# A change to a kernel

A Trainium2 kernel in raw Bass. Each change is traced through the code before it is run; then its result is given, and at the end why.

## The inputs

The reference program's inputs, by name, type and shape:

~~~text
L0_attn_x: float32 [8, 512, 128]
L0_attn_input_norm_w: float32 [128]
L0_attn_ffn_norm_w: float32 [128]
L0_attn_in_proj_W: float32 [128, 512]
L0_attn_conv_W: float32 [4, 1, 256]
L0_attn_conv_b: float32 [256]
L0_attn_dt_W: float32 [256, 256]
L0_attn_dt_b: float32 [256]
L0_attn_B_W: float32 [256, 64]
L0_attn_C_W: float32 [256, 64]
L0_attn_A_log: float32 [64]
L0_attn_out_proj_W: float32 [256, 128]
L0_attn_gate_W: float32 [128, 256]
L0_attn_up_W: float32 [128, 256]
L0_attn_down_W: float32 [256, 128]
L0_ffn_k0: bool [256, 512]
L0_ffn_k1: bool [512, 512]
L0_ffn_k2: bool [512, 128]
L0_ffn_s0: float32 []
L0_ffn_s1: float32 []
L0_ffn_s2: float32 []
~~~

## The kernel

This version passes the check below. Parts that the changes do not touch are left out, as marked.

~~~python
from contextlib import ExitStack
import concourse.bass as bass
from concourse import mybir
F32 = mybir.dt.float32
BF16 = mybir.dt.bfloat16
U8 = mybir.dt.uint8
ALU = mybir.AluOpType
ACT = mybir.ActivationFunctionType
P = 128
EPS = 1e-5
DT_MIN, DT_MAX = 0.001, 0.1
def mamba_and_binary_mlp_block(nc: bass.Bass, x, norm_w, ffn_w, in_w, conv_w, conv_b, dt_w, dt_b, b_w, c_w,
                               a_log, out_w, gate_w, up_w, down_w, k0, k1, k2, s0, s1, s2, out):
    B, T, D = x.shape
    E = in_w.shape[1] // 2
    N = a_log.shape[0]
    I = gate_w.shape[1]
    H1, H2 = k0.shape[1], k1.shape[1]
    EH = E // P
    IH = I // P
    NJ = T // P
    NP = 3
    Q = B // 2
    TAPS = conv_w.shape[0]
    PAD_L = (TAPS - 1) // 2
    TPAD = T + TAPS - 1
    assert D == P and 2 * N == P and T % P == 0
    TC = 16
    NC = T // TC
    HALF = B // 2
    HQ = Q // 2
    HROW = P // 2
    UROWS = NP * NP * HALF
    assert UROWS <= HROW
    QE = Q * E
    SELF = QE // 2
    RING = 4
    STEPS = 2 * TC
    LAG = 3
    TS = 4
    NDEC = 3
    NACC = 3
    BTS = STEPS // TS
    CYCLE = 3
    assert TS == NJ and CYCLE * BTS % NDEC == 0 and CYCLE * STEPS % NACC == 0
    TG = STEPS
    NG = T // TG
    BODIES = T // STEPS
    GT = TG // TC
    GTOK = GT * P
    u_stage = nc.dram_tensor("u_stage", (2, NP, HALF, T, E), BF16, kind="Internal").ap()
    dt_stage = nc.dram_tensor("dt_stage", (2, T // TS, Q, TS, E), F32, kind="Internal").ap()
    b_stage = nc.dram_tensor("b_stage", (NP, B, T, 2 * N), BF16, kind="Internal").ap()
    with ExitStack() as ctx:
        def sb(name, shape, dt=F32):
            return ctx.enter_context(nc.sbuf_tensor(name, shape, dt))
        def sem(name):
            return ctx.enter_context(nc.semaphore(name))
        ps = ctx.enter_context(nc.psum_tensor("ps", [P, 8, 512], F32))
        ident = sb("ident", [P, P])
        zero_w = sb("zero_w", [P, P])
        mhalf = sb("mhalf", [P, NJ])
        w_out = sb("w_out", [P, EH, D])
        w_gate = sb("w_gate", [P, I])
        w_up = sb("w_up", [P, I])
        w_down = sb("w_down", [P, IH, D])
# ... lines 67 to 87 left out
        def settle(eng):
            eng.wait_ge(weights, NWEIGHTS)
        def wait_all(eng, waits):
            settle(eng)
            for s, v in waits:
                if not (isinstance(v, int) and v <= 0):
                    eng.wait_ge(s, v)
        c1 = ctx.enter_context(ExitStack())
        x_tok = c1.enter_context(nc.sbuf_tensor("x_tok", [P, B, NJ, D], F32))
        w_in = c1.enter_context(nc.sbuf_tensor("w_in", [P, 2 * E], F32))
        w_tap = c1.enter_context(nc.sbuf_tensor("w_tap", [P, TAPS, E], F32))
        w_dt = c1.enter_context(nc.sbuf_tensor("w_dt", [P, EH, E], F32))
        cb_raw = c1.enter_context(nc.sbuf_tensor("cb_raw", [P, EH, 2, N], F32))
        w_cb = c1.enter_context(nc.sbuf_tensor("w_cb", [P, EH, 2, P], F32))
        dtb_bc = c1.enter_context(nc.sbuf_tensor("dtb_bc", [P, E], F32))
        with ExitStack() as c0:
            conv_bc = c0.enter_context(nc.sbuf_tensor("conv_bc", [P, TAPS, E], F32))
            with nc.Block() as block:
# ... lines 106 to 110 left out
                loads = [
# ... lines 112 to 115 left out
                    (w_out[:], out_w.rearrange("(h p) d -> p h d", p=P)),
                    (w_gate[:], gate_w), (w_up[:], up_w), (w_down[:], down_w.rearrange("(h p) d -> p h d", p=P)),
                    (fw_col[:], ffn_w.unsqueeze(1)),
                    (a_col[0:P:2, 0:1], a_log.unsqueeze(1)), (a_col[1:P:2, 0:1], a_log.unsqueeze(1)),
# ... lines 120 to 122 left out
                NFIRST = 16 * len(first_loads)
                NWEIGHTS = 16 * len(loads)
# ... lines 125 to 127 left out
                def _(sp):
                    sp.dma_start(x_rows[:, 0:2], tokens_in[:, 0:2]).then_inc(x_first_loaded, 16)
                    for dst, src in first_loads:
                        sp.dma_start(dst, src, allow_slow_non_contiguous=True).then_inc(first_weights, 16)
                @block.gpsimd
                def _(pool):
                    nc.gpsimd.memset(ident[:], 0.0).then_inc(const_zero, 1)
                    nc.gpsimd.memset(zero_w[:], 0.0)
                    nc.gpsimd.memset(mhalf[:], -0.5)
                    nc.gpsimd.memset(eps_t[:], EPS)
                    nc.gpsimd.memset(inv_d[:], 1.0 / D)
                    pool.wait_ge(const_zero, 1)
                    nc.gpsimd.affine_select(out=ident[:], in_=ident[:], compare_op=ALU.not_equal, fill=1.0, base=0,
                                            pattern=[[-1, P]], channel_multiplier=1).then_inc(const_done, 1)
                @block.vector
                def _(dve):
                    dve.wait_ge(first_weights, NFIRST)
                    for k in range(TAPS):
                        tap = nc.vector.tensor_tensor(w_tap[:, k, :], w_in[:, 0:E], conv_bc[:, k, :], ALU.mult)
                    tap.then_inc(taps_ready, 1)
        with c1:
            def pb(name, shape, dt=F32):
                return c1.enter_context(nc.sbuf_tensor(name, shape, dt))
# ... lines 151 to 169 left out
            S = {n: sem(n) for n in names.split()}
            STORES = 3
            def batches(eng, slot, filling=None):
                def run(q, bb):
                    def at(stage, d):
                        sq, sbb = q + (bb + d) // 2, (bb + d) % 2
                        if not isinstance(q, int) or 0 <= sq * 2 + sbb < B:
                            stage(sq, sbb)
                    slot(at)
# ... lines 179 to 187 left out
            def after(eng, name, n, per=1, back=0):
                if isinstance(n, int) and n - back < 0:
                    return
                eng.wait_ge(S[name], (n - back + 1) * per)
            NRM, BT, XC, DTT, CB, XCT = 0, 1, 2, 4, 6, 6
            with nc.Block() as block:
                @block.sync
                def _(sp):
                    for dst, src in loads:
                        sp.dma_start(dst, src, allow_slow_non_contiguous=True).then_inc(weights, 16)
                    sp.dma_start(x_rows[:, 2:B], tokens_in[:, 2:B]).then_inc(x_rest_loaded, 16)
                    def store(q, bb):
# ... lines 200 to 220 left out
                def _(pool):
# ... lines 222 to 241 left out
                    def log_err(q, bb):
                        n = q * 2 + bb
                        after(pool, "p_ready", n)
                        after(pool, "dt0_ready", n, back=1)
                        nc.gpsimd.tensor_tensor(soft[:, 2], soft[:, 2], soft[:, 1], ALU.subtract
                                                ).then_inc(S["log_err_ready"], 1)
                    def first_rest(q, bb):
                        n = q * 2 + bb
                        after(pool, "u_hi_ready", n)
                        after(pool, "u_split", n, back=1)
                        nc.gpsimd.tensor_tensor(u_rest[:], u_tok[:], u_parts[:, bb, 0], ALU.subtract
                                                ).then_inc(S["u_r1_ready"], 1)
                    def second_rest(q, bb):
                        n = q * 2 + bb
                        after(pool, "u_mid_ready", n)
                        nc.gpsimd.tensor_tensor(u_parts[:, bb, 2], u_rest[:], u_parts[:, bb, 1], ALU.subtract
                                                ).then_inc(S["u_split"], 1)
                    def slot(at):
                        at(norms, 1)
                        at(first_rest, -2)
                        at(log_err, -1)
                        at(second_rest, -2)
                    def prepare_scan():
                        pool.wait_ge(weights, NWEIGHTS)
                        for bb in range(2):
                            for kind in range(2):
                                m = nc.gpsimd.tensor_copy(w_cb[:, :, bb, (bb + kind) % 2:P:2], cb_raw[:, :, kind])
                        m.then_inc(S["cb_placed"], 1)
                        nc.gpsimd.memset(b_rows[:, 0], 0.0)
                    batches(pool, slot, prepare_scan)
                @block.tensor
                def _(pe):
                    pe.wait_ge(const_done, 1)
                    pe.wait_ge(taps_ready, 1)
                    def transpose_normed(q, bb):
                        n = q * 2 + bb
                        after(pe, "normed_ready", n)
                        after(pe, "z_ready", n, back=1)
                        for j in range(NJ):
                            m = nc.tensor.transpose(ps[:, NRM, j * P:(j + 1) * P], normed[:, bb, j], ident[:])
                        m.then_inc(S["normed_t_ready"], 1)
                    def project(q, bb):
# ... lines 284 to 286 left out
                        for h in range(EH):
                            for k in range(TAPS):
                                m = nc.tensor.matmul(ps[:, XC + h, :], w_tap[:, k, h * P:(h + 1) * P],
                                                     n_feat[:, bb, k:k + T], start=(k == 0), stop=(k == TAPS - 1))
                            m.then_inc(S["xc_proj_ready"], 1)
                        after(pe, "b_copied", n, back=1)
                        for h in range(EH):
                            m = nc.tensor.matmul(ps[:, NRM + h, :], w_in[:, E + h * P:E + (h + 1) * P],
                                                 n_feat[:, bb, PAD_L:PAD_L + T], start=True, stop=True)
                        m.then_inc(S["z_proj_ready"], 1)
                    def dt_products(q, bb):
                        n = q * 2 + bb
                        if isinstance(n, int) and n == 0:
                            pe.wait_ge(weights, NWEIGHTS)
                        after(pe, "xc_ready", n)
                        after(pe, "v_ready", n, back=1)
                        for j in range(NJ):
                            for h in range(EH):
                                m = nc.tensor.matmul(ps[:, DTT + j // 2, (j % 2) * E:(j % 2 + 1) * E],
                                                     xc_feat[:, bb, h, j:T:NJ], w_dt[:, h, :],
                                                     start=(h == 0), stop=(h == EH - 1))
                        m.then_inc(S["tok_proj_ready"], 1)
                    def bc_products(q, bb):
# ... lines 310 to 313 left out
                        for h in range(EH):
                            m = nc.tensor.matmul(ps[:, CB, :], w_cb[:, h, bb, :], xc_feat[:, bb, h, :],
                                                 start=(h == 0), stop=(h == EH - 1))
                        m.then_inc(S["c_proj_ready"], 1)
                        after(pe, "z_ready", n)
                        after(pe, "c_ready", n)
                        for j in range(NJ):
                            m = nc.tensor.transpose(
                                ps[:, BT, j * P:(j + 1) * P],
                                cb_feat[:, bb, bass.ds(q, 1), j:T:NJ].rearrange("n o t -> n (o t)"), ident[:])
                        m.then_inc(S["b_proj_ready"], 1)
                        for j in range(NJ):
                            for h in range(EH):
                                m = nc.tensor.transpose(
                                    ps[:, XCT + j // 2, (j % 2) * E + h * P:(j % 2) * E + (h + 1) * P],
                                    xc_feat[:, bb, h, j:T:NJ], ident[:])
                        m.then_inc(S["xc_t_ready"], 1)
                    def slot(at):
                        at(dt_products, -1)
                        at(transpose_normed, 0)
                        at(bc_products, -1)
                        at(project, 0)
# ... lines 336 to 340 left out
                    def normed_to_sbuf(q, bb):
                        n = q * 2 + bb
                        after(act, "normed_t_ready", n)
                        after(act, "z_proj_ready", n, back=2)
                        nc.scalar.activation(
                            n_feat[:, bb, PAD_L:PAD_L + T].rearrange("d (p j) -> d p j", j=NJ),
                            ps[:, NRM, :].rearrange("d (j p) -> d p j", j=NJ), ACT.Copy, scale=nw_col[:, 0:1]
                        ).then_inc(S["n_feat_ready"], 1)
                    def silus(q, bb):
                        n = q * 2 + bb
                        after(act, "xc_t_ready", n, back=2)
                        for h in range(EH):
                            act.wait_ge(S["xc_proj_ready"], n * EH + h + 1)
                            m = nc.scalar.activation(xc_feat[:, bb, h, :], ps[:, XC + h, :], ACT.Silu,
                                                     bias=cb_col[:, h:h + 1])
                        m.then_inc(S["xc_ready"], 1)
                        after(act, "z_proj_ready", n)
                        m = nc.scalar.activation(silu_z[:, :, bass.ds(n, 1), :].rearrange("p h o t -> p h (o t)"),
                                                 ps[:, NRM:NRM + EH, :], ACT.Silu)
                        m.then_inc(S["z_ready"], 1)
                    def c_to_sbuf(q, bb):
                        n = q * 2 + bb
                        after(act, "c_proj_ready", n)
                        nc.scalar.copy(cb_feat[:, bb, bass.ds(q, 1), :].rearrange("p o t -> p (o t)"),
                                       ps[:, CB, :]).then_inc(S["c_ready"], 1)
                    def dt_exp(q, bb):
                        n = q * 2 + bb
                        after(act, "v_ready", n)
                        nc.scalar.activation(soft[:, 0], soft[:, 0], ACT.Exp).then_inc(S["exp_ready"], 1)
                    def dt_log(q, bb):
                        n = q * 2 + bb
                        after(act, "p_ready", n)
                        nc.scalar.activation(soft[:, 0], soft[:, 1], ACT.Ln, bias=1.0).then_inc(S["ln_ready"], 1)
                    def first_parts(q, bb):
                        n = q * 2 + bb
                        if not (isinstance(q, int) and q == 0):
                            act.wait_ge(S[f"parts_stored{bb}"], q * (16 * STORES))
                        for kind, tok, parts, ready in (("u", u_tok, u_parts, "u_ready"),
                                                        ("b", b_tok, b_parts, "b_copied")):
                            after(act, ready, n)
                            nc.scalar.copy(half(kind, parts, bb, 0), tok[:]).then_inc(S[kind + "_hi_ready"], 1)
                    def half(kind, parts, bb, i):
                        return parts[:, bb, i, :, bb:P:2] if kind == "b" else parts[:, bb, i]
                    def second_parts(q, bb):
                        n = q * 2 + bb
                        for kind, rest, parts in (("u", u_rest, u_parts), ("b", b_rest, b_parts)):
                            after(act, kind + "_r1_ready", n)
                            nc.scalar.copy(half(kind, parts, bb, 1), rest[:]).then_inc(S[kind + "_mid_ready"], 1)
                    def slot(at):
                        at(first_parts, -2)
                        at(normed_to_sbuf, 0)
                        at(c_to_sbuf, -1)
                        at(dt_exp, -1)
                        at(second_parts, -2)
                        at(dt_log, -1)
                        at(silus, 0)
                    batches(act, slot)
                @block.vector
                def _(dve):
# ... lines 400 to 413 left out
                    def token_tile(n, j):
                        return x_tok[:, bass.ds(n, 1), j].rearrange("p o d -> p (o d)")
                    def normalize(q, bb):
                        n = q * 2 + bb
                        after(dve, "rms_ready", n)
                        after(dve, "normed_t_ready", n, back=2)
                        for j in range(NJ):
                            m = nc.vector.tensor_scalar(normed[:, bb, j], token_tile(n, j), mean_var[:, bb, j, 0:1],
                                                        nrm[:, 5, j:j + 1], ALU.subtract, ALU.mult)
                        m.then_inc(S["normed_ready"], 1)
                    def dt_bias(q, bb):
                        n = q * 2 + bb
                        after(dve, "tok_proj_ready", n)
                        if isinstance(n, int) and n == 0:
                            dve.wait_ge(weights, NWEIGHTS)
                        after(dve, "dt0_ready", n, back=1)
                        nc.vector.tensor_tensor(soft[:, 0],
                                                ps[:, DTT:DTT + 2, :].rearrange("p a (c e) -> p (a c) e", c=2),
                                                dtb_bc[:].unsqueeze(1).broadcast_to([P, NJ, E]), ALU.add
                                                ).then_inc(S["v_ready"], 1)
                    def b_to_sbuf(q, bb):
                        n = q * 2 + bb
                        after(dve, "b_proj_ready", n)
                        after(dve, "b_r1_ready", n, back=1)
                        nc.vector.tensor_copy(b_tok[:], ps[:, BT, :].rearrange("p (j n) -> p j n", j=NJ)[:, :, 1 - bb:P:2]
                                              ).then_inc(S["b_copied"], 1)
                    def exp_to_p(q, bb):
                        n = q * 2 + bb
                        after(dve, "exp_ready", n)
                        after(dve, "log_err_ready", n, back=1)
                        nc.vector.tensor_scalar(soft[:, 1], soft[:, 0], 1.0, None, ALU.min).then_inc(S["w1_step"], 1)
                        dve.wait_ge(S["w1_step"], n + 1)
                        nc.vector.tensor_scalar(soft[:, 2], soft[:, 1], 1.0, -1.0, ALU.add, ALU.add
                                                ).then_inc(S["p_ready"], 1)
# ... lines 448 to 465 left out
                    def first_rests(q, bb):
                        n = q * 2 + bb
                        after(dve, "b_hi_ready", n)
                        after(dve, "b_split", n, back=1)
                        nc.vector.tensor_tensor(b_rest[:], b_tok[:], b_parts[:, bb, 0, :, bb:P:2], ALU.subtract
                                                ).then_inc(S["b_r1_ready"], 1)
                    def second_rests(q, bb):
                        n = q * 2 + bb
                        after(dve, "b_mid_ready", n)
                        nc.vector.tensor_tensor(b_parts[:, bb, 2, :, bb:P:2], b_rest[:],
                                                b_parts[:, bb, 1, :, bb:P:2], ALU.subtract
                                                ).then_inc(S["b_split"], 1)
                    def slot(at):
                        at(moments, 1)
                        at(first_rests, -2)
                        at(dt_bias, -1)
                        at(normalize, 1)
                        at(b_to_sbuf, -1)
                        at(exp_to_p, -1)
                        at(second_rests, -2)
                        at(dt_and_u, -1)
                    def prepare_scan():
                        dve.wait_ge(const_done, 1)
                        for bb in range(2):
                            nc.vector.tensor_reduce(parity[:, bb:bb + 1], ident[:, bb:P:2], mybir.AxisListType.X, ALU.add)
                        nc.vector.memset(c_cols[:], 0.0)
                        nc.vector.memset(b_rows[:, 1], 0.0)
                    batches(dve, slot, prepare_scan)
        with ExitStack() as c2:
            def pb(name, shape, dt=F32):
                return c2.enter_context(nc.sbuf_tensor(name, shape, dt))
# ... lines 497 to 534 left out
            G = {n: sem(n) for n in names.split()}
            K_STATS, K_MOMENTS, K_RSTD_SUM, K_RSTD, K_SHIFT, K_XN, K_XN_T, K_XN_FEAT = -7, -6, -5, -4, -2, 0, 2, 3
            K_Y_T, K_GATED, K_OUT, K_X1, K_SQUARE, K_RRMS_SUM, K_RRMS, K_BASE, K_N2 = 6, (7, 8), 9, 11, 12, 13, 15, 18, 17
            K_N2_T, K_N2_FEAT = 19, 20
            K_GATE, K_GATE_TANH, K_SILU, K_UP, K_HID = 22, 24, (25, 26), (30, 32), 33
            K_H1, K_H1_RELU = (7, 11), ((9, 10), (13,))
            K_H2, K_H2_RELU = (14, 24), ((22, 23), (32,))
            K_LAST, K_RESULT = 33, 38
            H2_STEPS, LAST_STEPS = 8, 5
            def finish_groups(finish, i, k):
                if not (isinstance(i, int) and i < 2):
                    finish(i - 2, STEPS + k)
                if not (isinstance(i, int) and i < 1):
                    finish(i - 1, k)
                if not (isinstance(i, int) and i >= NG):
                    finish(i, k - STEPS)
            def finish_last(finish):
                for k in range(STEPS):
                    finish_groups(finish, BODIES, k)
                for k in range(STEPS, K_RESULT + 1):
                    finish(NG - 1, k)
            def after(eng, name, g, per=1, back=0):
                if isinstance(g, int) and g - back < 0:
                    return
                eng.wait_ge(G[name], (g - back + 1) * per)
            def columns(ap, part, steps):
                n = ap.shape[-1] // len(steps)
                return ap[:, part * n:(part + 1) * n]
            def share(items, part, parts):
                return items[part * len(items) // parts:(part + 1) * len(items) // parts]
# ... lines 565 to 575 left out
            contracted = sem("contracted")
            y_kept = sem("y_kept")
            c_placed = sem("c_placed")
            SELFP, FA, ACCP, YP, FB = 0, 2, 3, 6, 7
            LOADS = 2
            def chunks(eng, body):
                for i in range(3):
                    for k in range(STEPS):
                        body(i, k, i, 0)
                with eng.Fori(1, (BODIES - 1) // CYCLE) as r:
                    for m in range(CYCLE):
                        for k in range(STEPS):
                            body(r * CYCLE + m, k, m, r)
                for k in range(STEPS):
                    body(BODIES - 1, k, (BODIES - 1) % CYCLE, (BODIES - 1) // CYCLE)
            def acc_bank(m, k):
                return ACCP + (m * STEPS + k) % NACC
            def dec_slot(m, k):
                return (m * BTS + k // TS) % NDEC
            def dec_loads(m, r, k):
                return r * (CYCLE * BTS // NDEC) + (m * BTS + k // TS) // NDEC + 1
            def known(t):
                return isinstance(t, int)
            def wait_step(eng, s, t):
                if known(t) and t < 0:
                    return
                eng.wait_ge(s, t + 1)
            with nc.Block() as block:
                @block.sync
                def _(sp):
                    def load_dt(c, slot, waits):
                        wait_all(sp, waits)
                        for bb in range(2):
                            sp.dma_start(decay[bb:P:2, slot].rearrange("n q t e -> n (q t e)"),
                                         dt_stage[bb, bass.ds(c, 1)].rearrange("c q t e -> c (q t e)")
                                         .broadcast_to([N, Q * TS * E])
                                         ).then_inc(dt_loaded[slot], 16)
                    def load_u(t, cb, waits):
                        wait_all(sp, waits)
                        for f in range(2):
                            r0 = f * HROW
                            sp.dma_start(moving[r0:r0 + UROWS, cb].rearrange("r t e -> r (t e)"),
                                         u_stage[f, :, :, bass.ds(t, TC), :].rearrange("i b t e -> (i b) (t e)")
                                         .unsqueeze(0).broadcast_to([NP, NP * HALF, TC * E])
                                         ).then_inc(chunk_loaded[cb], 16)
                    def load_b(t, cb, batch):
                        for b in batch:
                            r0 = (b // HALF) * HROW
                            sp.dma_start(b_rows[r0 + b % HALF:r0 + UROWS:HALF, cb, (b // 2) % HQ]
                                         .rearrange("r t n -> r (t n)"),
                                         b_stage[:, b, bass.ds(t, TC), :].rearrange("j t n -> j (t n)")
                                         .unsqueeze(1).broadcast_to([NP, NP, TC * P])
                                         ).then_inc(b_loaded[cb], 16)
                    load_dt(0, 0, [])
                    load_u(0, 0, [])
                    load_b(0, 0, range(B))
                    load_dt(1, 1, [])
                    load_dt(2, 2, [])
                    load_u(TC, 1, [])
                    load_b(TC, 1, range(B))
                    for dst, src in ((k0_raw, k0), (k1_raw, k1), (k2_raw, k2)):
                        sp.dma_start(dst[:], src.rearrange("(h p) f -> p h f", p=P)).then_inc(bin_loaded, 16)
                    def load_tokens(g):
                        if not (known(g) and g == 0):
                            wait_all(sp, [(G["f_base"], g)])
                        for j in range(GT):
                            sp.dma_start(x_in[:, j, :], x[:, bass.ds(g * TG + j * TC, TC), :]
                                         ).then_inc(G["f_x_loaded"], 16)
                    def store(g):
                        wait_all(sp, [(G["f_result"], g + 1)])
                        for j in range(GT):
                            sp.dma_start(out[:, bass.ds(g * TG + j * TC, TC), :], result[:, j, :]
                                         ).then_inc(G["f_stored"], 16)
                    def body(i, m, last=False):
                        t0 = i * STEPS
                        def next_dt(kc, waiting=True):
                            if last and kc + 2 >= BTS:
                                return
                            used = t0 + kc * TS
                            load_dt(i * BTS + kc + 2, (m * BTS + kc + 2) % NDEC,
                                    [(self_state[1], used)] if waiting else [])
                        first = known(i) and i == 0
                        if not first:
                            load_u(t0 + TC, 1, [(acc_state, t0 + 1)])
                            load_b(t0 + TC, 1, range(0, 2))
                        next_dt(1)
                        if not first:
                            load_b(t0 + TC, 1, range(2, 5))
                        if not (known(i) and i < 2):
                            store(i - 2)
                        wait_all(sp, [(self_state[1], t0 + 2 * TS)])
                        if not first:
                            load_b(t0 + TC, 1, range(5, B))
                        next_dt(2, False)
                        next_dt(3)
                        next_dt(4)
                        if not last:
                            load_u(t0 + STEPS, 0, [(acc_state, t0 + TC + 1)])
                            load_b(t0 + STEPS, 0, range(0, 2))
                        next_dt(5)
                        load_tokens(i)
                        if not last:
                            load_b(t0 + STEPS, 0, range(2, 5))
                        next_dt(6)
                        if not last:
                            load_b(t0 + STEPS, 0, range(5, B))
                        next_dt(7)
                        next_dt(8)
                    for i in range(3):
                        body(i, i)
                    with sp.Fori(1, (BODIES - 1) // CYCLE) as r:
                        for m in range(CYCLE):
                            body(r * CYCLE + m, m)
                    body(BODIES - 1, (BODIES - 1) % CYCLE, True)
                    store(NG - 2)
                    store(NG - 1)
                    sp.wait_ge(G["f_stored"], 16 * GT * NG)
                @block.gpsimd
                def _(pool):
                    def decay_self(i, k, m):
                        t = i * STEPS + k
                        if k % 2 == 0:
                            pool.wait_ge(decay_ready, i * (STEPS // 2) + k // 2 + 1)
                        if known(t) and t == 0:
                            pool.wait_ge(start_zeroed, 1)
                        for p in range(HQ):
                            wait_step(pool, self_state[p], t - 1)
                            nc.gpsimd.tensor_tensor(decayed[:, p], decay[:, dec_slot(m, k), p, k % TS, :],
                                                    state[:, (k - 1) % RING, p * E:(p + 1) * E], ALU.mult
                                                    ).then_inc(self_decayed[p], 1)
                    def finish(g, k):
                        if k == K_RSTD_SUM:
                            after(pool, "f_mv_ready", g)
                            after(pool, "f_xn_ready", g, back=1)
                            nc.gpsimd.tensor_tensor(f_nrm[:, 0], f_mv[:, :, 1], eps_t[:, 0:GT], ALU.add
                                                    ).then_inc(G["f_rstd_sum"], 1)
                        if k == K_RSTD:
                            after(pool, "f_rstd_sum", g)
                            nc.gpsimd.tensor_tensor(f_nrm[:, 1], f_nrm[:, 0], mhalf[:, 0:GT], ALU.pow
                                                    ).then_inc(G["f_rstd_ready"], 1)
                        if k == K_RRMS_SUM:
                            after(pool, "f_sumsq_ready", g)
                            after(pool, "f_n2_ready", g, back=1)
                            nc.gpsimd.tensor_tensor(f_nrm[:, 2], sumsq[:], inv_d[:, 0:GT], ALU.mult
                                                    ).then_inc(G["f_mean_square"], 1)
                            after(pool, "f_mean_square", g)
                            nc.gpsimd.tensor_tensor(f_nrm[:, 2], f_nrm[:, 2], eps_t[:, 0:GT], ALU.add
                                                    ).then_inc(G["f_rrms_sum"], 1)
                        if k == K_RRMS:
                            after(pool, "f_rrms_sum", g)
                            nc.gpsimd.tensor_tensor(f_nrm[:, 3], f_nrm[:, 2], mhalf[:, 0:GT], ALU.pow
                                                    ).then_inc(G["f_rrms_ready"], 1)
                        if k == K_BASE:
                            after(pool, "f_x1_ready", g)
                            after(pool, "f_result", g, back=1)
                            nc.gpsimd.tensor_tensor(base[:], x_in[:], x1[:], ALU.add).then_inc(G["f_base"], 1)
                    def step(i, k, m, r):
                        decay_self(i, k, m)
                        finish_groups(finish, i, k)
                    chunks(pool, step)
                    finish_last(finish)
                @block.tensor
                def _(pe):
                    for f in range(NACC):
                        for h in range(2):
                            m = nc.tensor.matmul(ps[:, ACCP + f, h * E:(h + 1) * E], zero_w[:, :], w_gate[:, 0:E],
                                                 start=(h == 0), stop=(h == 1), skip_group_check=True)
                    m.then_inc(acc_state, 1)
                    def rows(f):
                        return slice(f * HROW, f * HROW + UROWS)
                    def acc_matmul(m, k, p):
                        cb, kk = (k // TC) % 2, k % TC
                        return nc.tensor.matmul(ps[:, acc_bank(m, k), p * E:(p + 1) * E],
                                                b_rows[rows(1), cb, p, kk, :], moving[rows(1), cb, kk, :],
                                                start=False, stop=False, skip_group_check=True)
                    def self_matmul(k, p):
                        cb, kk = (k // TC) % 2, k % TC
                        return nc.tensor.matmul(ps[:, SELFP + k % 2, p * E:(p + 1) * E], b_rows[rows(0), cb, p, kk, :],
                                                moving[rows(0), cb, kk, :], start=True, stop=True)
                    def wait_chunk(i, k):
                        cb, kk = (k // TC) % 2, k % TC
                        if kk == 0:
                            pe.wait_ge(chunk_loaded[cb], (i + k // STEPS + 1) * (16 * LOADS))
                            pe.wait_ge(b_loaded[cb], (i + k // STEPS + 1) * (16 * B))
                    def self_first():
                        wait_chunk(0, 0)
                        for p in range(HQ):
                            m = self_matmul(0, p)
                        m.then_inc(self_input, 1)
                    def products(i, k, m):
                        t = i * STEPS + k
                        ahead = not (known(t) and t + 1 >= T)
                        if ahead:
                            wait_chunk(i, k + 1)
                            wait_step(pe, self_state[1], t - 1)
                        wait_step(pe, acc_decayed, t)
                        for p in range(HQ):
                            acc = acc_matmul(m, k, p)
                            if p == HQ - 1:
                                acc.then_inc(acc_state, 1)
                            if ahead:
                                own = self_matmul(k + 1, p)
                                if p == HQ - 1:
                                    own.then_inc(self_input, 1)
                    def contract(i, k):
                        t = i * STEPS + k
                        if known(t) and t < 0:
                            return
                        cb, kk = (k // TC) % 2, k % TC
                        if kk == 0:
                            chunk = i * 2 + k // TC
                            pe.wait_ge(c_placed, chunk + 1)
                            if not (known(chunk) and chunk < 1):
                                pe.wait_ge(y_kept, chunk)
                        wait_step(pe, self_state[1], t)
                        wait_step(pe, acc_copied, t)
                        for q in range(Q):
                            m = nc.tensor.matmul(ps[q * 32:(q + 1) * 32, YP, 0:E],
                                                 c_cols[:, cb, q, kk * 2 * TC:(kk + 1) * 2 * TC],
                                                 state[:, k % RING, q * E:(q + 1) * E],
                                                 start=(kk == 0), stop=(kk == TC - 1))
                        m.then_inc(contracted, 1)
                    def step(i, k, m, r):
                        if known(i) and i == 0 and k == 0:
                            self_first()
                        products(i, k, m)
                        contract(i, k - LAG)
                        finish_groups(finish, i, k)
                    def finish(g, k):
                        if k == K_XN_T:
                            after(pe, "f_xn_ready", g)
                            after(pe, "f_hid_ready", g, back=1)
                            for j in range(GT):
                                m = nc.tensor.transpose(ps[:, FA, j * P:(j + 1) * P], xn[:, j], ident[:])
                            m.then_inc(G["f_xn_t_ready"], 1)
                        if k == K_Y_T:
                            pe.wait_ge(y_kept, (g + 1) * GT)
                            after(pe, "f_xn_feat_ready", g)
                            for h in range(EH):
                                for j in range(GT):
                                    m = nc.tensor.transpose(ps[:, FA, (h * GT + j) * P:(h * GT + j + 1) * P],
                                                            y_tok[:, j, h * P:(h + 1) * P], ident[:])
                            m.then_inc(G["f_y_t_ready"], 1)
                        j = k - K_OUT
                        if 0 <= j < GT:
                            if j == 0:
                                after(pe, "f_gated_ready", g)
                            for h in range(EH):
                                m = nc.tensor.matmul(ps[:, FA, j * P:(j + 1) * P], gated[:, h, j * P:(j + 1) * P],
                                                     w_out[:, h, :], start=(h == 0), stop=(h == EH - 1))
                            if j == GT - 1:
                                m.then_inc(G["f_proj_ready"], 1)
                        for r in range(2):
                            c = k - K_H1[r]
                            if 0 <= c < 2:
                                if c == 0 and r == 0 and known(g) and g == 0:
                                    pe.wait_ge(bin_ready, 3)
                                if c == 0 and r == 0:
                                    after(pe, "f_xn_feat_ready", g)
                                    after(pe, "f_result", g, back=1)
                                elif c == 0:
                                    pe.wait_ge(G["f_h1_ready"], g * 2 + r)
                                f = (2 * r + c) * P
                                m = nc.tensor.matmul(ps[:, FB, c * GTOK:(c + 1) * GTOK], w0[:, f:f + P], xn_feat[:],
                                                     start=True, stop=True)
                                if c == 1:
                                    m.then_inc(G["f_h1_proj"], 1)
                        if k == K_N2_T:
                            after(pe, "f_n2_ready", g)
                            for j in range(GT):
                                m = nc.tensor.transpose(ps[:, FA, j * P:(j + 1) * P], n2[:, j], ident[:])
                            m.then_inc(G["f_n2_t_ready"], 1)
                        h = k - K_GATE
                        if 0 <= h < IH:
                            if h == 0:
                                after(pe, "f_n2_feat_ready", g)
                            m = nc.tensor.matmul(ps[:, FA, h * GTOK:(h + 1) * GTOK], w_gate[:, h * P:(h + 1) * P],
                                                 n2_feat[:], start=True, stop=True)
                            if h == IH - 1:
                                m.then_inc(G["f_gate_ready"], 1)
                        if k in K_UP:
                            h = K_UP.index(k)
                            if h == 0:
                                after(pe, "f_silu_ready", g)
                            m = nc.tensor.matmul(ps[:, FA, h * GTOK:(h + 1) * GTOK], w_up[:, h * P:(h + 1) * P],
                                                 n2_feat[:], start=True, stop=True)
                            if h == IH - 1:
                                m.then_inc(G["f_up_ready"], 1)
                        for r in range(2):
                            part = k - K_H2[r]
                            if 0 <= part < H2_STEPS:
                                if part == 0 and r == 0:
                                    after(pe, "f_h1_ready", g, per=2)
                                elif part == 0:
                                    pe.wait_ge(G["f_h2_ready"], g * 2 + r)
                                for c, n in share([(c, n) for c in range(2) for n in range(H1 // P)], part, H2_STEPS):
                                    f = (2 * r + c) * P
                                    m = nc.tensor.matmul(ps[:, FB, c * GTOK:(c + 1) * GTOK], w1[:, n, f:f + P],
                                                         h1[:, n, :], start=(n == 0), stop=(n == H1 // P - 1))
                                if part == H2_STEPS - 1:
                                    m.then_inc(G["f_h2_proj"], 1)
                        part = k - K_LAST
                        if 0 <= part < LAST_STEPS:
                            if part == 0:
                                after(pe, "f_h2_ready", g, per=2)
                            if part == 1:
                                after(pe, "f_hid_ready", g)
                            terms = ([(h2[:, c], w2[:, c, :]) for c in range(H2 // P)]
                                     + [(gate[:, h], w_down[:, h, :]) for h in range(IH)])
                            for j, c in share([(j, c) for j in range(GT) for c in range(len(terms))], part, LAST_STEPS):
                                m = nc.tensor.matmul(ps[:, FB, j * P:(j + 1) * P], terms[c][0][:, j * P:(j + 1) * P],
                                                     terms[c][1], start=(c == 0), stop=(c == len(terms) - 1))
                            if part == LAST_STEPS - 1:
                                m.then_inc(G["f_sum_ready"], 1)
                    chunks(pe, step)
                    for k in range(LAG):
                        contract(BODIES - 1, STEPS - LAG + k)
                    finish_last(finish)
                @block.scalar
                def _(act):
                    act.wait_ge(weights, NWEIGHTS)
                    nc.scalar.activation(a_col[:, 1:2], a_col[:, 0:1], ACT.Exp).then_inc(a_exp, 1)
                    act.wait_ge(a_exp, 1)
                    nc.scalar.mul(a_col[:, 2:3], a_col[:, 1:2], -1.0).then_inc(a_ready, 1)
                    act.wait_ge(a_ready, 1)
                    def exp_decay(i, k, m, r):
                        t = i * STEPS + k
                        if known(t) and t >= T:
                            return
                        slot, ts = dec_slot(m, k), k % TS
                        if ts == 0:
                            act.wait_ge(dt_loaded[slot], dec_loads(m, r, k) * (16 * 2))
                        pair = decay[:, slot, :, ts:ts + 2, :].rearrange("p q t e -> p q (t e)")
                        nc.scalar.activation(pair, pair, ACT.Exp, scale=a_col[:, 2:3]).then_inc(decay_ready, 1)
                    def place_c(chunk, cb):
                        for bb in range(2):
                            m = nc.scalar.mul(
                                c_cols[:, cb, :, bb * TC:bb * TC + (TC - 1) * (2 * TC + 1) + 1:2 * TC + 1],
                                cb_feat[:, bb, :, bass.ds(chunk * TC, TC)], parity[:, bb:bb + 1])
                        m.then_inc(c_placed, 1)
                    def copy_state(i, k, m):
                        t = i * STEPS + k
                        if known(t) and t < 0:
                            return
                        act.wait_ge(acc_state, t + 2)
                        if not (known(t) and t == T - 1):
                            wait_step(act, acc_decayed, t + 1)
                        wait_step(act, contracted, t - RING)
                        nc.scalar.copy(state[:, k % RING, SELF:QE], ps[:, acc_bank(m, k), :]).then_inc(acc_copied, 1)
                    def step(i, k, m, r):
                        if known(i) and i == 0 and k == 0:
                            exp_decay(0, 0, 0, 0)
                        if k % 2 == 0:
                            exp_decay(i, k + 2, m, r)
                            copy_state(i, k - 2, m)
                            copy_state(i, k - 1, m)
                        if known(i) and i == 0 and k == 4:
                            place_c(1, 1)
                        chunk = i * 2 + k // TC
                        if k % TC == LAG + 8 and not (known(i) and i == 0 and k < TC or known(chunk) and chunk == NC - 1):
                            place_c(chunk + 1, (k // TC + 1) % 2)
                        finish_groups(finish, i, k)
                    def finish(g, k):
                        if k == K_XN:
                            after(act, "f_shift_ready", g)
                            act.wait_ge(G["f_x_loaded"], (g + 1) * (16 * GT))
                            after(act, "f_x1_ready", g, back=1)
                            for j in range(GT):
                                m = nc.scalar.activation(xn[:, j], x_in[:, j], ACT.Identity, bias=f_nrm[:, 4, j:j + 1],
                                                         scale=f_nrm[:, 1, j:j + 1])
                            m.then_inc(G["f_xn_ready"], 1)
                        if k == K_N2:
                            after(act, "f_rrms_ready", g)
                            after(act, "f_n2_t_ready", g, back=1)
                            for j in range(GT):
                                m = nc.scalar.activation(n2[:, j], x1[:, j], ACT.Copy, scale=f_nrm[:, 3, j:j + 1])
                            m.then_inc(G["f_n2_ready"], 1)
                        if k == K_SQUARE:
                            after(act, "f_x1_ready", g)
                            after(act, "f_rrms_ready", g, back=1)
                            for j in range(GT):
                                m = nc.scalar.activation(square[:, j], x1[:, j], ACT.Square, accum_out=sumsq[:, j:j + 1])
                            m.then_inc(G["f_sumsq_ready"], 1)
                        if k == K_GATE_TANH:
                            after(act, "f_gate_ready", g)
                            after(act, "f_sum_ready", g, back=1)
                            nc.scalar.activation(gate[:].rearrange("p h t -> p (h t)"), ps[:, FA, :], ACT.Tanh,
                                                 scale=0.5).then_inc(G["f_gate_tanh_ready"], 1)
                    place_c(0, 0)
                    chunks(act, step)
                    copy_state(BODIES - 1, STEPS - 2, (BODIES - 1) % CYCLE)
                    copy_state(BODIES - 1, STEPS - 1, (BODIES - 1) % CYCLE)
                    finish_last(finish)
                @block.vector
                def _(dve):
                    nc.vector.memset(state[:, RING - 1, 0:SELF], 0.0).then_inc(start_zeroed, 1)
                    def step(i, k, m, r):
                        t = i * STEPS + k
                        if k % 2 == 0:
                            dve.wait_ge(decay_ready, i * (STEPS // 2) + k // 2 + 1)
                        dve.wait_ge(acc_state, t + 1)
                        wait_step(dve, acc_copied, t - NACC)
                        nc.vector.tensor_tensor(ps[:, acc_bank(m, k), :].rearrange("p (q e) -> p q e", q=HQ),
                                                decay[:, dec_slot(m, k), HQ:Q, k % TS, :],
                                                ps[:, acc_bank(m, k - 1), :].rearrange("p (q e) -> p q e", q=HQ), ALU.mult
                                                ).then_inc(acc_decayed, 1)
                        chunk = i * 2 + k // TC
                        if k % TC == LAG and not (known(t) and t < TC):
                            keep_y(chunk - 1, i + k // TC - 1, (k // TC + 1) % 2)
                        wait_step(dve, self_input, t)
                        wait_step(dve, contracted, t - RING)
                        for p in range(Q // 2):
                            wait_step(dve, self_decayed[p], t)
                            nc.vector.tensor_tensor(state[:, k % RING, p * E:(p + 1) * E], decayed[:, p],
                                                    ps[:, SELFP + k % 2, p * E:(p + 1) * E], ALU.add
                                                    ).then_inc(self_state[p], 1)
                        if known(i) and i == 0:
                            binary_weights(k)
                        finish_groups(finish, i, k)
                    def binary_weights(k):
                        if k == 10:
                            dve.wait_ge(weights, NWEIGHTS)
                            nc.vector.tensor_scalar(s_fold[:], s_col[:, 1:3], 2.0, None, ALU.mult).then_inc(bin_step, 1)
                        if k == 12:
                            dve.wait_ge(bin_loaded, 16 * 3)
                            nc.vector.tensor_tensor(w0[:], k0_raw[:, 0, :], k0_raw[:, 1, :], ALU.subtract).then_inc(bin_step, 1)
                        if k == 14:
                            nc.vector.tensor_scalar(w2[:], k2_raw[:], 2.0, -1.0, ALU.mult, ALU.add).then_inc(bin_step, 1)
                        if k == 16:
# ... lines 1005 to 1010 left out
                    def keep_y(chunk, g, cb):
                        dve.wait_ge(contracted, (chunk + 1) * TC)
                        after(dve, "f_y_t_ready", g, back=1)
                        nc.vector.tensor_copy(y_tok[:, cb], ps[:, YP, 0:E]).then_inc(y_kept, 1)
                    def finish(g, k):
                        if k == K_STATS:
# ... lines 1017 to 1106 left out
_INS = ["L0_attn_x", "L0_attn_input_norm_w", "L0_attn_ffn_norm_w", "L0_attn_in_proj_W", "L0_attn_conv_W",
# ... lines 1108 to 1110 left out
def kernel(**inputs):
# ... lines 1112 to 1114 left out
    from concourse.bass_utils import run_bass_kernel_spmd as _run
    nc = _bacc.Bacc("TRN2", target_bir_lowering=False, num_devices=1)
    arrays, args = {}, []
    for name in _INS:
# ... lines 1119 to 1122 left out
        args.append(nc.dram_tensor(f"in_{name}_dram", a.shape, _mybir.dt.from_np(a.dtype), kind="ExternalInput").ap())
    shape = tuple(inputs["L0_attn_x"].shape)
    args.append(nc.dram_tensor("out_0_dram", shape, _mybir.dt.from_np(_np.dtype("float32")), kind="ExternalOutput").ap())
# ... lines 1126 to 1129 left out
~~~

## The check

Each version is built for the chip and then run in the instruction-level simulator with its race detector on. The run must end, and the outputs must be finite and agree with the reference within bounds. A version can fail by a data race, a semaphore race, a deadlock, NaN or inf, wrong values, a read of memory that it has not written, or a refusal by the build. The simulator fills memory that was never written with NaN and refuses most reads of bytes that still belong to an earlier tile.

## Change 1, to the kernel above

~~~diff
--- before.py
+++ after.py
@@ -795,12 +795,16 @@
                                                  state[:, k % RING, q * E:(q + 1) * E],
                                                  start=(kk == 0), stop=(kk == TC - 1))
                         m.then_inc(contracted, 1)
+                    def keep_clock():
+                        nc.tensor.matmul(ps[:, YP, E:E + P], ident[:], w_gate[:, 0:P], start=False, stop=False,
+                                         skip_group_check=True)
                     def step(i, k, m, r):
                         if known(i) and i == 0 and k == 0:
                             self_first()
                         products(i, k, m)
                         contract(i, k - LAG)
                         finish_groups(finish, i, k)
+                        keep_clock()
                     def finish(g, k):
                         if k == K_XN_T:
                             after(pe, "f_xn_ready", g)
~~~

### Trace

1. The diff has one hunk, in the scan's TensorE block.
- It adds `keep_clock`: one matmul into `ps[:, YP, E:E + P]` (bank 6, all 128 partitions), stationary `ident[:]`, moving `w_gate[:, 0:P]`, `start=False`, no wait, no increment.
- It calls `keep_clock()` last in the PE `step`, once per t = 0..T-1.

2. Sizes. `xc_feat[:, bb, h, j:T:NJ]` with NJ = TS = 4 gives T = 512, so BODIES = 16. The zeroing matmuls fill `ps[:, ACCP + f, h * E:(h + 1) * E]` for h = 0, 1, and `copy_state` copies that whole 512-column bank, so E = 256. The new output is columns 256..383 of bank 6.

3. Are the operands legal and written? Both are fp32 SBUF slices of 128×128; the output is 128 fp32 columns inside one bank. `ident` was written by `memset` and `affine_select`, and PE waited `const_done`. `w_gate` came under `weights`, and PE waited `pe.wait_ge(weights, NWEIGHTS)` in `dt_products` at n = 0. Nothing printed rewrites either during the scan. No space is added.

4. Does `start=False` add onto unwritten PSUM? Bank 6 was `CB` and `XCT` in the first phase. `ps[:, CB, :]` was written over all 512 columns and 128 partitions, so columns 256..383 hold finite data. The matmul either adds `w_gate` values or overwrites. At most 16 additions pass before `contract` with `start=(kk == 0)` clears the bits again. The sums stay finite, and no printed line of the scan reads those columns.

5. Does it damage the y accumulation? `contract` writes `ps[q * 32:(q + 1) * 32, YP, 0:E]`. The Trainium skill, "PSUM — Partial Sum Buffer", states that only a `first_mm` matmul clears written-bits, and that a write sets bits only on its own columns. `keep_clock` has `start=False` and columns 256..383, so columns 0..255 keep their bits and sums. The same page says matmuls complete in program order. Column tiles sharing a bank are allowed, and neither matmul is a row tile. Values are intact.

6. Who else touches bank 6? VectorE does, in `keep_y`: `dve.wait_ge(contracted, (chunk + 1) * TC)` and then `tensor_copy(y_tok[:, cb], ps[:, YP, 0:E]).then_inc(y_kept, 1)`. The read covers all four quadrants.

7. How does the passing version keep PE off bank 6 during that copy? `contract` at `kk == 0` waits `pe.wait_ge(y_kept, chunk)`. Chunk 0 by hand:
- PE step t = 18 runs `contract(i, 15)`, and `contracted` reaches 16.
- DVE step t = 19 (`k % TC == LAG`) runs `keep_y(0, ...)`, which waits for `contracted` ≥ 16.
- PE step t = 19 runs `contract(i, 16)`, chunk 1, and waits for `y_kept` ≥ 1.

In the passing version no PE write to bank 6 lies between the increment to 16 and that wait.

8. With the change, does `keep_clock` of step 18 fall into that gap? It is issued after the matmul that raises `contracted` to 16 and before the `y_kept` wait of step 19.
- Ordered after the copy? The waits PE passes beforehand are `acc_decayed` ≥ 19, `self_state[1]` ≥ 18 and `acc_copied` ≥ 16. All come from instructions ahead of DVE's `keep_y` in step 19, or from ScalarE. The PE `finish(0, -14)` matches no printed constant and emits nothing.
- Ordered before the copy? DVE step 19 waits for `acc_state` ≥ 20. The initial zeroing gives 1 and `products` of step t gives t + 2, so 20 comes from step 18's `products`, which precedes `keep_clock`. `contracted` ≥ 16 also precedes it. `after(dve, "f_y_t_ready", g, back=1)` has g = 0 and returns without waiting. The `self_input` wait stands after `keep_y`.

Neither direction has an edge. The matmul starts right behind the contracting matmul, just as the copy is released.

9. Do disjoint columns save it? The PSUM page cited in step 5 states that a TensorE write and a VectorE read on one bank × quadrant collide even at disjoint columns, and that guarding must go by bank, not by address. Both accesses span partitions 0..127 of bank 6. This is a bank conflict.

10. Later trips. Chunk 15 has the same pattern at PE step 258 against DVE step 259, and chunk 30 at 498 against 499. Chunk 31 is contracted after `chunks(pe, step)`, with no `keep_clock` behind it. `keep_clock` of step 19 follows the `y_kept` wait and is ordered after the copy.

11. Semaphores. No increment or wait is added or removed, so counts are unchanged and no cycle can form. The neighbours on PE, the last matmul of `finish` and the next `acc_matmul`, write other banks. VectorE's `finish` is partly left out and is not relied on.

12. Weighing. Operands, values and semaphore counts hold. The one fault is the unordered pair of step 8, which is missing its edge on every schedule and is first met at step 18/19. The forecast is a data race reported as a PSUM bank conflict on bank 6 between `keep_clock` and `keep_y`.

Verdict before the run: it fails with a data race (chance of passing: 17 in 100).

### Result

The version failed with a data race.

~~~text
PsumBankConflict: PSUM bank conflict (core 0): DVE READ(ps) and the earlier PE WRITE(ps) both use PSUM bank 6, partitions 0-31, and nothing orders them: the earlier instruction is PE instruction #455 and engine DVE is only synchronized with PE instructions through #454.
Prior Instruction I-4084 :  PE Matmult out=[dt.float32@ps_set+3328:[[4096, 128], [1, 128]]] in=[dt.float32@w_gate_set:[[256, 128], [1, 128]], dt.float32@ident_set:[[128, 128], [1, 128]]] start_tensor_calc=False stop_tensor_calc=False tile_size=(128, 128) tile_position=(0, 0) 
Current Instruction I-9274 : DVE TensorCopy wait:S[contracted]>=16 out=[dt.float32@y_tok_set:[[512, 128], [1, 256]]] in=[dt.float32@ps_set+3072:[[4096, 128], [1, 256]]]  update:S[y_kept]++1
~~~

## Trying a fix

Step 8 found it: PE #455 is `keep_clock` of step 18, and DVE's wait `contracted` >= 16 reaches only #454, the contracting matmul. On closing steps `keep_clock` must precede `contract`, so the existing increment covers it; every step keeps its matmul.

~~~diff
--- before.py
+++ after.py
@@ -803,7 +803,11 @@
                             self_first()
                         products(i, k, m)
+                        closing = k % TC == LAG - 1
+                        if closing:
+                            keep_clock()
                         contract(i, k - LAG)
                         finish_groups(finish, i, k)
-                        keep_clock()
+                        if not closing:
+                            keep_clock()
                     def finish(g, k):
                         if k == K_XN_T:
~~~

At `k % TC == 2`, `keep_clock` now follows the earlier `y_kept` wait and precedes the matmul that raises `contracted` to a multiple of 16. On every other step it lies between those two edges, or before chunk 0. No count or space changes. The remaining risk is a second fault beyond the first copy, such as the accumulation state of bank 6; columns 256..383 stay disjoint from `0:E`, so this risk is small. Chance of passing: 91 in 100.

The patched version passed the check.

The run confirms the order in the simulator; the patched version was not run on a chip. The patch cures the fault and keeps every added matmul; on closing steps it gives up only the place behind `contract` and `finish_groups`. The forecast's "follows the earlier `y_kept` wait" is false at t = 2 and 18: the first such wait is in step 19, and none is needed before it. For the same reason "On every other step it lies between those two edges, or before chunk 0" is false at t = 3 to 17. At t = 2 `contract` emits nothing.

## Why change 1 failed

The deciding rule is in the Trainium skill, "PSUM — Partial Sum Buffer": two engines on one bank × quadrant collide even at disjoint columns. Before the change, no PE write to bank 6 lay between the `contracted` increment that closes a chunk and the next `y_kept` wait.

By that page a chip raises `PSUM_COLLISION` when the two overlap, and the reader mostly gets wrong data (not run).

The trace in hindsight. Steps 8 and 9 decided it. The counts 19, 18, 16, 20 and the step pairs 258/259 and 498/499 recount correctly.

Step 11 is false in "The neighbours on PE, the last matmul of `finish` ... write other banks": in step 18 `finish` emits nothing, and the predecessor is the `contract` matmul into bank 6. Step 10 is false in "Chunk 31 is contracted after `chunks(pe, step)`": only t = 509..511 are, while t = 496..508 are contracted in steps 499 to 511, each with a `keep_clock` behind it. Its conclusion stands, since the last increment of chunk 31 has none behind it. Step 5 is false in "only a `first_mm` matmul clears written-bits": by the same page a PE transpose of 1- or 2-byte elements clears them too. `keep_clock` is neither, so its conclusion stands.

Step 3 rested on the left-out part of `batches` for the `weights` wait at n = 0. The patched version keeps a `keep_clock` call in every step and passes, which settles the outcome of steps 3 to 5 for the simulator. The trace named no second fault, and the run showed none.

To carry over. When a matmul is added into unused columns of a PSUM bank that VectorE or ScalarE also reads or writes, order it before that access, through an increment on the matmul or on a later one, or after it, through a PE wait on the access. With nothing that orders them the two conflict wherever they share a bank and quadrant, whatever the columns.
